# A change to a kernel

A Trainium2 kernel in raw Bass. Each change is traced through the code before it is run; then its result is given, and at the end why.

## The inputs

The reference program's inputs, by name, type and shape:

~~~text
L0_attn_x: float32 [1, 2048, 512]
L0_attn_W_DQ: float32 [128, 512]
L0_attn_W_UQ: float32 [2048, 128]
L0_attn_W_QR: float32 [1024, 128]
L0_attn_W_DKV: float32 [128, 512]
L0_attn_W_UK: float32 [2048, 128]
L0_attn_W_UV: float32 [2048, 128]
L0_attn_W_KR: float32 [64, 512]
L0_attn_W_O: float32 [512, 2048]
L0_ffn_weight: float32 [512, 512]
L0_ffn_lora_A: float32 [8, 16, 512]
L0_ffn_lora_B: float32 [8, 512, 16]
L0_ffn_router_w: float32 [8, 512]
~~~

## The kernel

This version passes the check below. Parts that the changes do not touch are left out, as marked.

~~~python
from contextlib import ExitStack
import concourse.bass as bass
from concourse import mybir
from concourse.alu_op_type import AluOpType as ALU
ACT = mybir.ActivationFunctionType
AX = mybir.AxisListType
F32 = mybir.dt.float32
F32R = mybir.dt.float32r
P = 128
SEQ = 2048
DIM = 512
KC = DIM // P
TILES = SEQ // P
HEADS = 16
LAT = 128
ROT = 64
HALF = ROT // 2
# ... lines 18 to 21 left out
QK_SCALE = (P + ROT) ** -0.5
# ... lines 23 to 25 left out
GROUP = 4
# ... lines 27 to 30 left out
C_ROUTER = C_A + ER
C_KV = C_ROUTER + EXPERTS
C_Q = C_KV + LAT
C_KR = C_Q + LAT
C_ALL = C_KR + 2 * ROT
SMALL = C_Q - C_A
COUPLES = TILES // 2
CT = 2 * P
UNITS = 2 * COUPLES
UHEADS = HEADS // 2
# ... lines 41 to 47 stand in the diff
        eng.wait_ge(sem, count)
def raw(ap):
    return ap.bitcast(F32)
class Persistent:
    def __init__(self, nc, ctx):
        def sb(name, shape, dt):
            return ctx.enter_context(nc.sbuf_tensor(name, shape, dt))
        self.cos = sb("cos", [P, SEQ + CT], F32)
        self.sin = sb("sin", [P, SEQ + CT], F32)
        self.absorb_h = sb("absorb_h", [P, HQ], F32R)
# ... lines 58 to 60 left out
        self.cq_h = sb("cq_h", [P, SEQ + CT], F32R)
        self.cq_l = sb("cq_l", [P, SEQ + CT], F32R)
        self.causal = sb("causal", [P, CT], F32)
        self.ones = sb("ones", [P, 32], F32)
class Top:
    def __init__(self, nc, ctx):
        self.head_rows = ctx.enter_context(nc.sbuf_tensor("head_rows", [P, HQ], F32, side="right"))
        self.sums = ctx.enter_context(nc.sbuf_tensor("sums", [P, 512], F32, side="right"))
        with ExitStack() as lent:
            self.q_h, self.q_l, self.rot_hh, self.rot_l0 = (
                lent.enter_context(nc.sbuf_tensor(name, [P, HQ], F32R, side="right"))
                for name in ("q_h0", "q_l0", "rot_hh0", "rot_l0"))
# ... lines 73 to 75 left out
def prepare(nc, keep, x, w_all, w_uq, w_uk, w_qr, lora_b, cos, sin, keys, values, linear, turned_out):
    ctx = ExitStack()
    with ctx:
        def sb(name, shape, dt=F32):
            return ctx.enter_context(nc.sbuf_tensor(name, shape, dt))
        def ps(name, shape):
            return ctx.enter_context(nc.psum_tensor(name, shape, F32))
        def sem(name):
            return ctx.enter_context(nc.semaphore(name))
        x_all = sb("x_all", [P, TILES, DIM])
        w_stage = sb("w_stage", [P, KC, C_ALL])
        w_h = sb("w_h", [P, KC, C_ALL], F32R)
        w_l = sb("w_l", [P, KC, C_ALL], F32R)
        xn = sb("xn", [P, GROUP, DIM])
        y = sb("y", [P, GROUP, DIM])
        qr_stage = sb("qr_stage", [P, 2 * GT])
        b_stage = sb("b_stage", [P, DIM])
        b_h = sb("b_h", [P, DIM], F32R)
# ... lines 94 to 100 stand in the diff
        turn_l = sb("turn_l", [P, GROUP, P], F32R)
        weighted = sb("weighted", [P, GROUP, ER])
        rot_a = sb("rot_a", [P, GT])
        rot_b = sb("rot_b", [P, GT])
        ident = sb("ident", [P, P])
        prod = [[w_stage[:, 2 * n + m // 2, (m % 2) * 512:(m % 2 + 1) * 512] for m in range(4)] for n in range(2)]
        rot_f = [x_all[:, 8 + 2 * n:10 + 2 * n, :] for n in range(2)]
        rot_hl = [x_all[:, 4 * n:4 * n + 4, :].bitcast(F32R).rearrange("p (w e) n -> p w e n", w=2) for n in range(2)]
        stats = sb("stats", [P, GROUP, 6])
        moments = sb("moments", [P, GROUP, 2])
# ... lines 111 to 151 left out
        y_done = sem("y_done")
        rope_s = sem("rope_s")
        r_scored = sem("r_scored")
        r_read = sem("r_read")
        r_added = sem("r_added")
        r_high, r_low = sem("r_high"), sem("r_low")
        turned_stored = sem("turned_stored")
        keys_out, values_out, y_out = sem("keys_out"), sem("values_out"), sem("y_out")
        uq = x_all[:, 2 * GROUP:3 * GROUP, :].rearrange("p a n -> p (a n)")
        uk = x_all[:, 3 * GROUP:4 * GROUP, :].rearrange("p a n -> p (a n)")
# ... lines 162 to 168 stand in the diff
            def load_x(g, signal):
                sp.dma_start(x_all[:, g * GROUP:(g + 1) * GROUP, :],
                             x[g * GT:(g + 1) * GT, :].rearrange("(a p) n -> p a n", p=P)).then_inc(signal, 16)
            for a in range(GROUP):
                sp.dma_start(x_all[:, a, :], x[a * P:(a + 1) * P, :]).then_inc(x_first[a], 16)
            for c in range(KC):
                sp.dma_start(w_stage[:, c, :], w_all[c * P:(c + 1) * P, :]).then_inc(w_in[c], 16)
            sp.dma_start(uq, w_uq).then_inc(uqk_in, 16)
            sp.dma_start(uk, w_uk).then_inc(uqk_in, 16)
            load_x(1, x_next)
# ... lines 179 to 182 left out
            sp.wait_ge(absorbed, 2)
            load_x(2, x_late)
            sp.wait_ge(x_late, 16)
            load_x(3, x_late)
            def store_rows(g):
                sp.wait_ge(work_used, WORK * g + GROUP)
                sp.dma_start(values[bass.ds(g * GROUP, GROUP), :, :].rearrange("a p n -> p a n"),
                             raw(value_out[:, :, :])).then_inc(values_out, 16)
                sp.wait_ge(rope_s, ROPE * (g + 1))
                out = keys[bass.ds(g * GROUP, GROUP), :, :]
# ... lines 193 to 200 stand in the diff
                sp.dma_start(linear[bass.ds(g * GROUP, GROUP), :, :].rearrange("a p n -> p a n"),
                             y[:, :, :]).then_inc(y_out, 16)
            store_rows(GROUPS - 1)
            for n in range(2):
                sp.wait_ge(r_low, n + 1)
                sp.dma_start(turned_out[n].rearrange("w p n -> p w n"),
                             raw(rot_hl[n]).rearrange("p w e n -> p w (e n)")).then_inc(turned_stored, 16)
            for a in range(GROUP):
                t = (GROUPS - 1) * GROUP + a
                sp.wait_ge(y_done, t + 1)
                sp.dma_start(linear[t], y[:, a, :]).then_inc(y_out, 16)
            sp.wait_ge(turned_stored, 32)
            sp.wait_ge(keys_out, 16 * KEY_STORES * GROUPS)
            sp.wait_ge(values_out, 16 * GROUPS)
            sp.wait_ge(y_out, 16 * (GROUPS - 1 + GROUP))
        @block.gpsimd
        def _(pool):
# ... lines 218 to 222 left out
            for t in (keep.cos, keep.sin, raw(keep.cq_h[:, :]), raw(keep.cq_l[:, :])):
                nc.gpsimd.memset(t[:, SEQ:SEQ + CT], 0.0).then_inc(constants, 1)
# ... lines 225 to 227 left out
            nc.gpsimd.affine_select(out=keep.causal[:, :], in_=keep.causal[:, :], compare_op=ALU.is_ge, fill=0.0,
                                    base=0, pattern=[[1, CT]], channel_multiplier=-1).then_inc(constants, 1)
            nc.gpsimd.memset(keep.ones[:, :], 1.0).then_inc(constants, 1)
        CONSTANTS = 1 + EXPERTS + 4 + 3
        @block.tensor
        def _(pe):
            def absorb():
                pe.wait_ge(uqk_in, 32)
                for h in range(HEADS):
                    mm = pe.matmul(base_ps[:, h // 4, (h % 4) * P:(h % 4 + 1) * P], uq[:, h * P:(h + 1) * P],
                                   uk[:, h * P:(h + 1) * P], start=True, stop=True)
                    if h % 8 == 7:
                        mm.then_inc(absorbed, 1)
            pe.wait_ge(constants, CONSTANTS)
            def turn_x(a, n):
                pe.wait_ge(norm_done, n + a + 1)
                since(pe, turn_used, n + a - 1)
                for c in range(KC):
                    mm = pe.transpose(turn_ps[:, a % 2, c * P:(c + 1) * P], xn[:, a, c * P:(c + 1) * P], ident[:, :])
                mm.then_inc(turned, 1)
            for a in range(GROUP):
                turn_x(a, 0)
            def rotary(n, banks):
                for m in range(4):
                    w, out = slice((4 * n + m) * P, (4 * n + m + 1) * P), banks[:, m // 2, (m % 2) * CT:(m % 2 + 1) * CT]
                    pe.matmul(out, keep.qr_h[:, w], keep.cq_h[:, 0:CT], start=True, stop=False)
                    pe.matmul(out, keep.qr_h[:, w], keep.cq_l[:, 0:CT], start=False, stop=False)
                    mm = pe.matmul(out, keep.qr_l[:, w], keep.cq_h[:, 0:CT], start=False, stop=True)
                mm.then_inc(r_scored, 1)
            def group(g, first=False, last=False):
                for a in range(GROUP):
                    pe.wait_ge(turn_used, GROUP * g + a + 1)
                    since(pe, work_used, WORK * g + (a - 1 if a else 0))
                    n = 0
                    for c in range(KC):
                        if first and a == 0:
                            pe.wait_ge(w_low, c + 1)
                        for xs, ws in ((xt_h, w_h), (xt_l, w_h), (xt_h, w_l)):
                            mm = pe.matmul(work_ps[:, a % 2, 0:SMALL], xs[:, c, a * P:(a + 1) * P],
                                           ws[:, c, C_A:C_Q], start=(n == 0), stop=(n == 3 * KC - 1))
                            n += 1
                    mm.then_inc(worked, 1)
                for k, col in enumerate((C_KV, C_Q, C_KR)):
                    pe.wait_ge(work_used, WORK * g + GROUP + k - 1)
                    n = 0
                    for c in range(KC):
                        for ws, xs in ((w_h, xt_h), (w_l, xt_h), (w_h, xt_l)):
                            mm = pe.matmul(work_ps[:, (GROUP + k) % 2, :], ws[:, c, col:col + P], xs[:, c, :],
                                           start=(n == 0), stop=(n == 3 * KC - 1))
                            n += 1
                    mm.then_inc(worked, 1)
                    if first and k == 0:
                        absorb()
                if first:
                    pe.wait_ge(absorb_split, 2)
                since(pe, y_done, GROUP * g)
# ... lines 284 to 287 left out
                for a in range(GROUP):
                    if last and a == 2:
                        pe.wait_ge(r_read, 8)
                    if a == GROUP - 1:
                        pe.wait_ge(weighted_done, g + 1)
                        pe.wait_ge(work_used, WORK * g + GROUP + 2)
                        for b in range(GROUP):
                            mm = pe.transpose(work_ps[:, 1, b * P:(b + 1) * P], weighted[:, b, :], ident[:, :])
                        mm.then_inc(lora_turned, 1)
                    n = 0
                    for c in range(KC):
                        for xs, ws in ((xt_h, w_h), (xt_l, w_h), (xt_h, w_l)):
                            mm = pe.matmul(base_ps[:, a, :], xs[:, c, a * P:(a + 1) * P], ws[:, c, 0:DIM],
                                           start=(n == 0), stop=False)
                            n += 1
                mm.then_inc(based, 1)
# ... lines 304 to 307 left out
                if first:
# ... lines 309 to 317 left out
            group(0, first=True)
# ... lines 319 to 321 left out
        @block.scalar
        def _(act):
            def deviations(g):
                act.wait_ge(var_done, g + 1)
                since(act, rstd_done, g)
# ... lines 327 to 343 left out
            def group(g, first=False, last=False):
                since(act, values_out, 16 * g)
# ... lines 346 to 348 left out
                since(act, keys_out, 16 * KEY_STORES * g)
                act.wait_ge(worked, WORK * g + GROUP + 1)
                nc.scalar.copy(key_out[:, :, 0:P],
# ... lines 352 to 354 left out
                if first:
                    for half in range(2):
                        act.wait_ge(absorbed, half + 1)
                        nc.scalar.copy(keep.absorb_h[:, half * HW:(half + 1) * HW],
# ... lines 359 to 361 left out
                if first:
# ... lines 363 to 378 left out
                since(act, y_out, 16 * g)
# ... lines 380 to 382 left out
            group(0, first=True)
# ... lines 384 to 386 left out
        @block.vector
        def _(dve):
            tiles_seen = dve.alloc_register("tiles_seen")
            dve.reg_mov(tiles_seen, GROUP)
            def statistics(g, first=False):
                for a in range(GROUP):
                    if first:
# ... lines 394 to 410 left out
            def turn_x(a, n):
                dve.wait_ge(turn_high, n + a + 1)
                cols = slice(a * P, (a + 1) * P)
# ... lines 414 to 418 left out
            statistics(0, first=True)
# ... lines 420 to 428 left out
            def group(g, first=False, last=False):
                for a in range(GROUP):
                    dve.wait_ge(work_high, (WORK - 1) * g + a + 1)
                    nc.vector.tensor_copy(small[:, a, :], work_ps[:, a % 2, 0:ER + EXPERTS])
                    nc.vector.tensor_tensor(value_out[:, a, P:SV], work_ps[:, a % 2, C_KV - C_A:SMALL],
                                            value_out[:, a, 0:P], ALU.subtract).then_inc(work_used, 1)
                dve.wait_ge(work_high, (WORK - 1) * g + GROUP + 1)
                nc.vector.tensor_tensor(key_out[:, :, P:2 * P], work_ps[:, 0, :].rearrange("p (a t) -> p a t", a=GROUP),
                                        key_out[:, :, 0:P], ALU.subtract).then_inc(work_used, 1)
# ... lines 438 to 441 left out
                expo, best, second, rest = rt[1:]
# ... lines 443 to 454 left out
                then(nc.vector.scalar_tensor_tensor(out=rest[:, :, :], in0=best[:, :, :], scalar=-3.0e38, in1=logits,
                                                    op0=ALU.mult, op1=ALU.add))
                then(nc.vector.tensor_reduce(r1[:, :], rest[:, :, :], AX.X, ALU.max))
                then(nc.vector.tensor_tensor(second[:, :, :], rest[:, :, :], most, ALU.is_equal))
                then(nc.vector.tensor_tensor(rest[:, :, :], second[:, :, :], ranks, ALU.mult))
                then(nc.vector.tensor_reduce(r1[:, :], rest[:, :, :], AX.X, ALU.max))
                then(nc.vector.tensor_tensor(second[:, :, :], rest[:, :, :], most, ALU.is_equal))
                then(nc.vector.tensor_tensor(rest[:, :, :], best[:, :, :], second[:, :, :], ALU.add))
                dve.wait_ge(router_e, g + 1)
                then(nc.vector.tensor_tensor(rest[:, :, :], rest[:, :, :], expo[:, :, :], ALU.mult))
                then(nc.vector.tensor_reduce(r1[:, :], rest[:, :, :], AX.X, ALU.add))
                then(nc.vector.reciprocal(r1[:, :], r1[:, :]))
                nc.vector.scalar_tensor_tensor(out=rw[:, :, :], in0=rest[:, :, :], scalar=LORA_SCALE, in1=most,
# ... lines 468 to 475 left out
                if first:
                    for half in range(2):
                        dve.wait_ge(absorb_high, half + 1)
                        cols = slice(half * HW, (half + 1) * HW)
# ... lines 480 to 484 left out
                if first:
                    dve.wait_ge(rest_in, 48)
                dve.wait_ge(worked, WORK * g + WORK)
                nc.vector.tensor_tensor(rot_a[0:ROT, :], work_ps[0:ROT, 0, :], keep.cos[0:ROT, bass.ds(g * GT, GT)],
                                        ALU.mult).then_inc(rope_s, 1)
                nc.vector.tensor_tensor(rot_b[0:ROT, :], work_ps[ROT:P, 0, :], keep.sin[ROT:P, bass.ds(g * GT, GT)],
                                        ALU.mult).then_inc(work_used, 1)
                dve.wait_ge(work_used, WORK * (g + 1))
                nc.vector.tensor_tensor(rot_a[0:HALF, :], rot_a[0:HALF, :], rot_b[0:HALF, :],
                                        ALU.subtract).then_inc(rope_s, 1)
                nc.vector.tensor_tensor(rot_a[HALF:ROT, :], rot_a[HALF:ROT, :], rot_b[HALF:ROT, :],
# ... lines 496 to 504 stand in the diff
                    nc.vector.tensor_tensor(b_l[:, :], b_stage[:, :], b_h[:, :], ALU.subtract).then_inc(rest_low, 1)
                    dve.wait_ge(rest_high, 2)
                    nc.vector.tensor_tensor(keep.qr_l[:, :], qr_stage[:, :], keep.qr_h[:, :], ALU.subtract).then_inc(rest_low, 1)
                    dve.wait_ge(x_next, 16)
                if not last:
                    if not first:
                        dve.wait_ge(x_late, 16 * g)
                    statistics(g + 1)
                    inverses(g + 1)
# ... lines 514 to 529 left out
            def turn_queries(n, banks):
                dve.wait_ge(r_scored, n + 1)
                cos, sin = (w[:, 0:CT].unsqueeze(1).to_broadcast([P, 2, CT]) for w in (keep.cos, keep.sin))
                even, odd = (banks[:, eo, :].rearrange("p (g t) -> p g t", g=2) for eo in range(2))
                for out, rows, angle in zip(prod[n], (even, odd, even, odd), (cos, sin, sin, cos)):
                    nc.vector.tensor_tensor(out.rearrange("p (g t) -> p g t", g=2), rows, angle, ALU.mult).then_inc(r_read, 1)
# ... lines 536 to 543 left out
            group(0, first=True)
# ... lines 545 to 547 left out
FULL, CORNER, LATE = range(3)
class Unit:
    def __init__(self, couple, par, added):
        self.couple, self.par = couple, par
        self.added = added
# ... lines 553 to 557 left out
def sweep(eng, pair):
    def two(t, unit, k, prev):
        pair(t, unit, k, 0, FULL, prev)
        pair(t + 1, unit, k + 1, 1, FULL, FULL)
    def units(m, before, added, prev):
        for par in range(2):
            unit = Unit(m, par, added + par * (4 * m + 2))
            t = before + par * (2 * m + 2)
            pair(t, unit, 2 * m, 0, CORNER, prev)
            pair(t + 1, unit, 2 * m + 1, 1, LATE, CORNER)
            prev = LATE
            if not (isinstance(m, int) and m == 0):
                two(t + 2, unit, 0, LATE)
                prev = FULL
                if not (isinstance(m, int) and m == 1):
                    with eng.Fori(1, m) as n:
                        two(t + 2 + 2 * n, unit, 2 * n, FULL)
    units(0, 0, 0, None)
    units(1, 4, 4, LATE)
    done, adds = eng.alloc_register("pairs_done"), eng.alloc_register("adds_done")
    eng.reg_mov(done, 12)
    eng.reg_mov(adds, 16)
    with eng.Fori(2, COUPLES - 1) as m:
        units(m, eng.snap(done, min_val=12, max_val=PAIRS), eng.snap(adds, min_val=16, max_val=2 * PAIRS), FULL)
        eng.reg_add(done, done, 4 * m + 4)
        eng.reg_add(adds, adds, 8 * m + 4)
    before = PAIRS - 4 * COUPLES
# ... lines 585 to 591 stand in the diff
        def sb(name, shape, dt=F32):
            return ctx.enter_context(nc.sbuf_tensor(name, shape, dt))
        def sem(name):
            return ctx.enter_context(nc.semaphore(name))
        key_slot = [sb(f"key_slot{n}", [P, SK], F32R) for n in range(2)]
        value_slot = [sb(f"value_slot{n}", [P, SV], F32R) for n in range(2)]
        q_h = [top.q_h, sb("q_h1", [P, HQ], F32R)]
        q_l = [top.q_l, sb("q_l1", [P, HQ], F32R)]
        rot_hh = [top.rot_hh, sb("rot_hh1", [P, HQ], F32R)]
        rot_l0 = [top.rot_l0, sb("rot_l01", [P, HQ], F32R)]
        prob = [sb(f"prob{n}", [P, HW]) for n in range(2)]
        prob_h = [sb(f"prob_h{n}", [P, HW], F32R) for n in range(2)]
        prob_l = [sb(f"prob_l{n}", [P, HW], F32R) for n in range(2)]
        total = [top.total, sb("total1", [P, HQ])]
        head_rows, sums = top.head_rows, top.sums
# ... lines 607 to 609 left out
        early_sums = sb("early_sums", [EARLY * UHEADS, CT])
        score_ps = ctx.enter_context(nc.psum_tensor("score_ps", [P, 2, HW], F32))
        out_ps = ctx.enter_context(nc.psum_tensor("out_ps", [P, 4, 512], F32))
        zeroed = sem("zeroed")
        keys_in, values_in = sem("keys_in"), sem("values_in")
        scored = sem("scored")
        exp_done = sem("exp_done")
        bounded = sem("bounded")
        clipped = sem("clipped")
        high_done = sem("high_done")
        begun = sem("begun")
        summed = sem("summed")
        split = sem("split")
        weighed = sem("weighed")
        out_read = sem("out_read")
        q_scored = sem("q_scored")
        q_high = sem("q_high")
        q_split = sem("q_split")
        r_scored = sem("r_scored")
        r_read = sem("r_read")
        r_step = sem("r_step")
        passed = sem("passed")
        scattered = sem("scattered")
        first_scattered = sem("first_scattered")
        summed_up = sem("summed_up")
        sums_read = sem("sums_read")
        weights_in = sem("weights_in")
        early_in, inverted, inverses_out = sem("early_in"), sem("inverted"), sem("inverses_out")
        heads_stored, sums_stored = sem("heads_stored"), sem("sums_stored")
# ... lines 639 to 649 stand in the diff
            def pair(t, unit, k, slot, kind, prev):
                loaded = 16 * t
                if not isinstance(t, int):
                    sp.reg_mov(loads_before, loaded)
                    loaded = sp.snap(loads_before, min_val=0, max_val=16 * PAIRS)
                since(sp, scored, 2 * (t - 1))
                since(sp, keys_in, loaded)
                sp.dma_start(raw(key_slot[slot][:, :]), one_of(keys, k)).then_inc(keys_in, 16)
                since(sp, weighed, 2 * (t - 1))
                since(sp, values_in, loaded)
                sp.dma_start(raw(value_slot[slot][:, :]), one_of(values, k)).then_inc(values_in, 16)
            sweep(sp, pair)
            sp.wait_ge(heads_stored, 16 * (UNITS - 1))
            sp.wait_ge(sums_stored, 16 * (UNITS - 1))
            sp.wait_ge(weights_in, 32)
            sp.wait_ge(inverses_out, 16)
# ... lines 666 to 672 stand in the diff
                pool.wait_ge(sums_read, n + 1)
                pool.dma_start(one_of(sums_out, n).rearrange("(q g) t -> q (g t)", g=2),
                               sums[0:P:32, :]).then_inc(sums_stored, 16)
            queries = pool.alloc_register("queries")
            pool.reg_mov(queries, 3)
            def during(n, par, first=False, has_next=True, has_second=True):
                if has_next:
                    since(pool, passed, 16 * n)
                    pool.wait_ge(q_scored, queries)
                    pool.reg_add(queries, queries, 2)
                    gather(pool, n + 1, 1 - par, scattered)
                if not first:
                    store(n - 1)
                if has_second:
                    pool.wait_ge(r_step, 4 * n + 4)
                    pool.dma_start(turned[bass.ds(n + 2, 1), :, :, :].rearrange("a w p n -> p (a w) n"),
                                   raw(rot_hl[:, :, :, :]).rearrange("p w e n -> p w (e n)")).then_inc(passed, 16)
            during(0, 0, first=True)
# ... lines 691 to 697 left out
            pool.wait_ge(scored, 2 * (PAIRS - 2 * COUPLES) + 1)
# ... lines 699 to 704 left out
        @block.tensor
        def _(pe):
            def latent(couple, heads, half):
                tokens = bass.ds(couple * CT, CT)
                for h in range(HH):
                    head = heads * UHEADS + half * HH + h
                    w, out = slice(head * P, (head + 1) * P), score_ps[:, half, h * CT:(h + 1) * CT]
                    pe.matmul(out, keep.absorb_h[:, w], keep.cq_h[:, tokens], start=True, stop=False)
                    pe.matmul(out, keep.absorb_h[:, w], keep.cq_l[:, tokens], start=False, stop=False)
                    mm = pe.matmul(out, keep.absorb_l[:, w], keep.cq_h[:, tokens], start=False, stop=True)
                mm.then_inc(q_scored, 1)
            def rotary(couple, heads):
                tokens = bass.ds(couple * CT, CT)
                for n in range(4):
                    w = slice((4 * heads + n) * P, (4 * heads + n + 1) * P)
                    out = out_ps[:, 2 + n // 2, (n % 2) * CT:(n % 2 + 1) * CT]
                    pe.matmul(out, keep.qr_h[:, w], keep.cq_h[:, tokens], start=True, stop=False)
                    pe.matmul(out, keep.qr_h[:, w], keep.cq_l[:, tokens], start=False, stop=False)
                    mm = pe.matmul(out, keep.qr_l[:, w], keep.cq_h[:, tokens], start=False, stop=True)
                mm.then_inc(r_scored, 1)
            def sum_up(par, bank):
                for q in range(4):
                    mm = pe.matmul(bank[q * 32:(q + 1) * 32, :], keep.ones[:, :],
# ... lines 728 to 734 stand in the diff
                        return heads[:, half * HH:(half + 1) * HH, P:CT]
                    return buffer[:, half * HW + c * 512:half * HW + (c + 1) * 512]
                for c in range(1 if kind == LATE else 2):
                    out = score_ps[:, half, c * 512:(c + 1) * 512]
# ... lines 739 to 747 stand in the diff
                first = kind == CORNER
                for c in range(2):
                    if turned_before is not None:
                        pe.wait_ge(r_read, 4 * turned_before + 2 * c + 2)
                    out = out_ps[:, 2 * half + c, :]
                    cols = slice(c * 512, (c + 1) * 512)
                    p_h, p_l = prob_h[half][:, cols], prob_l[half][:, cols]
                    if kind == LATE:
                        out = out.rearrange("p (h t) -> p h t", t=CT)[:, :, P:CT]
                        cols = slice(c * 256, (c + 1) * 256)
                        p_h, p_l = (p[half][:, cols].rearrange("p (h t) -> p h t", t=P) for p in (prob_h, prob_l))
                    pe.matmul(out, high, p_h, start=first, stop=False)
                    pe.matmul(out, high, p_l, start=False, stop=False)
                    mm = pe.matmul(out, low, p_h, start=False, stop=last)
                mm.then_inc(weighed, 1)
# ... lines 763 to 768 stand in the diff
                    since(pe, scattered, 16 * SPREADS * n)
                if kind == LATE and unit.has_next:
                    pe.wait_ge(q_split, 2 * n + 3)
                since(pe, exp_done, 2 * t - 1)
                scores(0, par, slot, kind)
                if prev in (LATE, FULL):
                    pe.wait_ge(values_in, 16 * t)
                    weigh(t - 1, 0, 1 - slot, prev, kind == CORNER)
                if kind == LATE and unit.has_next:
                    pe.wait_ge(q_split, 2 * n + 4)
                since(pe, exp_done, 2 * t)
                scores(1, par, slot, kind)
                if prev is not None:
                    if prev == CORNER:
                        since(pe, out_read, 2 * n)
                    weigh(t - 1, 1, 1 - slot, prev, kind == CORNER, n if prev == CORNER and unit.has_second else None)
                if kind == CORNER:
                    if prev is not None:
                        pe.wait_ge(summed, unit.added)
                        pe.wait_ge(out_read, 2 * n - 1)
                        sum_up(1 - par, out_ps[:, 0, :])
                    if unit.has_next:
                        for half in range(2):
                            pe.wait_ge(exp_done, 2 * t + 1 + half)
                            latent(unit.next_couple, 1 - par, half)
                    pe.wait_ge(values_in, 16 * (t + 1))
                    since(pe, sums_read, n)
                    weigh(t, 0, slot, CORNER, False)
                    if unit.has_second:
                        since(pe, out_read, 2 * n)
# ... lines 799 to 805 stand in the diff
                weigh(PAIRS - 1, half, 1, FULL, True)
            pe.wait_ge(exp_done, 2 * PAIRS)
            pe.wait_ge(summed, 2 * (PAIRS - UNITS))
            sum_up(1, score_ps[:, 0, 0:512])
        @block.scalar
        def _(act):
            def latent_high(unit, par, half):
                act.wait_ge(q_scored, 2 * unit + half + 1)
                nc.scalar.copy(q_h[par][:, half * HW:(half + 1) * HW], score_ps[:, half, :]).then_inc(q_high, 1)
            def read_out(unit, half):
                if half == 0:
                    since(act, heads_stored, 16 * unit)
                nc.scalar.copy(head_rows[:, half * HW:(half + 1) * HW],
                               out_ps[:, 2 * half:2 * half + 2, :]).then_inc(out_read, 1)
            def read_sums(n, bank):
                act.wait_ge(summed_up, n + 1)
                since(act, sums_stored, 16 * n)
                nc.scalar.copy(sums[:, :], bank[:, 0:512]).then_inc(sums_read, 1)
            def pair(t, unit, k, slot, kind, prev):
                n, par = unit.n, unit.par
                width = HW // 2 if kind == LATE else HW
                def exponential(half):
                    act.wait_ge(scored, 2 * t + half + 1)
                    since(act, split, 2 * t + half - 1)
                    if kind == LATE:
                        act.wait_ge(begun, 2 * n + half + 1)
                    if kind == FULL:
                        act.wait_ge(summed, unit.added + 2 * k + half + 1)
                    if kind == CORNER and prev is not None:
                        act.wait_ge(summed, unit.added + half - 1)
                    nc.scalar.activation(prob[half][:, 0:width], score_ps[:, half, 0:width], ACT.Exp,
                                         scale=QK_SCALE).then_inc(exp_done, 1)
                def high(half):
                    act.wait_ge(clipped, 2 * t + half + 1)
                    since(act, weighed, 2 * t + half - 1)
                    nc.scalar.copy(prob_h[half][:, 0:width], prob[half][:, 0:width]).then_inc(high_done, 1)
                def begin(half):
                    since(act, summed_up, n - 1)
                    act.wait_ge(clipped, 2 * t + half + 1)
                    nc.scalar.copy(total[par][:, half * HW:(half + 1) * HW], prob[half][:, :]).then_inc(begun, 1)
                if kind != CORNER:
                    for half in range(2):
                        exponential(half)
                        high(half)
                    return
                exponential(0)
                if prev is not None:
                    act.wait_ge(weighed, 2 * t - 1)
                    read_out(n - 1, 0)
                high(0)
                exponential(1)
                begin(0)
                high(1)
                if prev is not None:
                    read_sums(n - 1, out_ps[:, 0, :])
                    act.wait_ge(weighed, 2 * t)
# ... lines 862 to 870 left out
            for half in range(2):
                act.wait_ge(weighed, 2 * PAIRS - 1 + half)
                read_out(UNITS - 1, half)
            read_sums(UNITS - 1, score_ps[:, 0, :])
        @block.vector
        def _(dve):
            def latent_low(unit, par, half):
                dve.wait_ge(q_high, 2 * unit + half + 1)
                cols = slice(half * HW, (half + 1) * HW)
                nc.vector.tensor_tensor(q_l[par][:, cols], score_ps[:, half, :], q_h[par][:, cols],
                                        ALU.subtract).then_inc(q_split, 1)
            def turn(n, couple):
                dve.wait_ge(r_scored, n + 1)
                tokens = bass.ds(couple * CT, CT)
                cos, sin = (w[:, tokens].unsqueeze(1).to_broadcast([P, 2, CT]) for w in (keep.cos, keep.sin))
                even, odd = (out_ps[:, 2 + eo, :].rearrange("p (g t) -> p g t", g=2) for eo in range(2))
                for out, rows, angle in zip(prod, (even, even, odd, odd), (cos, sin, sin, cos)):
                    nc.vector.tensor_tensor(out[:, :].rearrange("p (g t) -> p g t", g=2), rows, angle,
# ... lines 889 to 893 left out
            def split_turned(n):
                since(dve, passed, 16 * n)
# ... lines 896 to 900 left out
            def by_head(half, kind):
                tokens = P if kind == LATE else CT
                return prob[half][:, 0:HH * tokens].rearrange("p (h t) -> p h t", t=tokens)
            def clip(t, n, half, kind):
                p = prob[half][:, 0:HH * (P if kind == LATE else CT)]
                dve.wait_ge(exp_done, 2 * t + half + 1)
                if kind == FULL:
# ... lines 908 to 910 left out
                dve.wait_ge(bounded, 4 * n + (2 if kind == LATE else 0) + half + 1)
# ... lines 912 to 914 left out
            def add(t, par, half, kind):
                sums = total[par][:, half * HW:(half + 1) * HW].rearrange("p (h t) -> p h t", t=CT)
                sums = sums[:, :, P if kind == LATE else 0:CT]
                dve.wait_ge(clipped, 2 * t + half + 1)
                nc.vector.tensor_tensor(sums, sums, by_head(half, kind), ALU.add).then_inc(summed, 1)
            def low(t, half, kind):
                p, p_h, p_l = (b[half][:, 0:HH * (P if kind == LATE else CT)] for b in (prob, prob_h, prob_l))
                dve.wait_ge(high_done, 2 * t + half + 1)
                nc.vector.tensor_tensor(p_l, p, p_h, ALU.subtract).then_inc(split, 1)
            def pair(t, unit, k, slot, kind, prev):
                n, par = unit.n, unit.par
                clip(t, n, 0, kind)
                if prev == LATE:
                    dve.wait_ge(begun, 2 * n if kind == CORNER else 2 * n + 2)
                if prev == FULL:
                    dve.wait_ge(summed, unit.added - 2 if kind == CORNER else unit.added + 2 * k)
                if prev in (LATE, FULL):
                    add(t - 1, 1 - par if kind == CORNER else par, 1, prev)
                low(t, 0, kind)
                clip(t, n, 1, kind)
                if kind == LATE:
                    dve.wait_ge(begun, 2 * n + 1)
                if kind == FULL:
                    dve.wait_ge(summed, unit.added + 2 * k + 1)
                if kind != CORNER:
                    add(t, par, 0, kind)
                low(t, 1, kind)
# ... lines 942 to 947 left out
                if unit.has_second:
                    if kind == LATE and isinstance(unit.couple, int) and unit.couple == 0:
                        add_turned(n)
                        split_turned(n)
                    if kind == FULL and prev == LATE:
                        add_turned(n)
                    if kind == FULL and isinstance(k, int) and k == 1:
                        split_turned(n)
                if not unit.has_next and kind == FULL and isinstance(k, int) and k == 1:
# ... lines 957 to 962 left out
            add(PAIRS - 1, 1, 1, FULL)
def combine(nc, top, x, heads_in, sums_in, inverses, linear, out):
    ctx = ExitStack()
    with ctx:
        def sb(name, shape, dt=F32):
            return ctx.enter_context(nc.sbuf_tensor(name, shape, dt))
        def sem(name):
            return ctx.enter_context(nc.semaphore(name))
        SCALED, SPLIT = (4, 7), (10, 13)
        late_sums = sb("late_sums", [(UNITS - EARLY) * UHEADS, CT])
        merged_h = sb("merged_h", [P, HEADS, DIM], F32R)
        merged_l = sb("merged_l", [P, HEADS, DIM], F32R)
        rows = [sb(f"rows{n}", [P, HEADS, P]) for n in range(2)]
# ... lines 976 to 983 left out
        sum_ps = ctx.enter_context(nc.psum_tensor("sum_ps", [P, 2, DIM], F32))
# ... lines 985 to 1004 left out
        block = ctx.enter_context(nc.Block())
# ... lines 1006 to 1009 left out
        @block.sync
        def _(sp):
            def load_rows(t, par):
                since(sp, rows_split, 2 * (t - 1))
                tokens = slice(par * P, (par + 1) * P)
                for half in range(2):
                    unit, heads = bass.ds(t - par + half, 1), slice(half * UHEADS, (half + 1) * UHEADS)
                    sp.dma_start(rows[par][:, heads, :], heads_in[unit, :, :].rearrange(
                        "a p (h t) -> (a p) h t", t=CT)[:, :, tokens]).then_inc(rows_in[par], 16)
# ... lines 1019 to 1021 left out
            def load_rest(t, par):
                since(sp, finished, t - 1)
# ... lines 1024 to 1049 left out
        @block.gpsimd
# ... lines 1051 to 1059 left out
        @block.tensor
        def _(pe):
            for h in range(HEADS):
                since(pe, merge_split, h - 3)
                pe.matmul(merge_ps[:, h % 4, :], top.uv[:, h, :], top.wo[:, h, :], start=True, stop=True).then_inc(merged, 1)
            def couple(n, first=False):
                for par in range(2):
                    t = 2 * n + par
                    since(pe, times[par], n)
                    for half in range(2):
                        pe.wait_ge(rows_split, 2 * t + half + 1)
                        for h in range(half * UHEADS, (half + 1) * UHEADS):
                            if first and par == 0:
# ... lines 1073 to 1075 left out
                            mm = pe.matmul(sum_ps[:, par, :], rows_l[par][:, h, :], merged_h[:, h, :],
                                           start=False, stop=(h == HEADS - 1))
                    mm.then_inc(projected[par], 1)
            couple(0, first=True)
            with pe.Fori(1, COUPLES) as n:
                couple(n)
        @block.scalar
        def _(act):
            def high_half(t, par, half):
                heads = slice(half * UHEADS, (half + 1) * UHEADS)
                act.wait_ge(scaled, 2 * t + half + 1)
                nc.scalar.copy(rows_h[par][:, heads, :], rows[par][:, heads, :]).then_inc(rows_high, 1)
            def high_rows(t, par, n):
                since(act, projected[par], n)
                for half in range(2):
                    high_half(t, par, half)
            def gates(par, n):
                act.wait_ge(gate_in[par], 32 * (n + 1))
                since(act, times[par], n)
# ... lines 1095 to 1107 left out
        @block.vector
        def _(dve):
            def scale_half(par, n, half):
                heads = slice(half * UHEADS, (half + 1) * UHEADS)
                dve.wait_ge(rows_in[par], 32 * (n + 1))
                dve.wait_ge(scale_spread[par], n + 1)
                nc.vector.tensor_tensor(rows[par][:, heads, :], rows[par][:, heads, :], scale[par][:, heads, :],
                                        ALU.mult).then_inc(scaled, 1)
            def split_half(t, par, half):
                heads = slice(half * UHEADS, (half + 1) * UHEADS)
                dve.wait_ge(rows_high, 2 * t + half + 1)
                nc.vector.tensor_tensor(rows_l[par][:, heads, :], rows[par][:, heads, :], rows_h[par][:, heads, :],
# ... lines 1120 to 1128 left out
            def finish(t, par, n):
                dve.wait_ge(projected[par], n + 1)
                dve.wait_ge(gated, t + 1)
                since(dve, stored[par], 16 * n)
# ... lines 1133 to 1160 left out
def program(nc, x, w_all, w_uq, w_uk, w_qr, lora_b, w_uv, w_o, cos, sin, out):
    keys = nc.dram_tensor("keys", [TILES, P, SK], F32, kind="Internal").ap()
    values = nc.dram_tensor("values", [TILES, P, SV], F32, kind="Internal").ap()
    linear = nc.dram_tensor("linear", [TILES, P, DIM], F32, kind="Internal").ap()
    heads_rows = nc.dram_tensor("heads_rows", [UNITS, P, HQ], F32, kind="Internal").ap()
    sums = nc.dram_tensor("sums_rows", [UNITS, UHEADS, CT], F32, kind="Internal").ap()
    inverses = nc.dram_tensor("inverses", [UNITS, UHEADS, CT], F32, kind="Internal").ap()
# ... lines 1168 to 1175 left out
def layout(L0_attn_x, L0_attn_W_DQ, L0_attn_W_UQ, L0_attn_W_QR, L0_attn_W_DKV, L0_attn_W_UK, L0_attn_W_UV,
# ... lines 1177 to 1184 left out
    w_qr = L0_attn_W_QR.reshape(2, 4, 2, HALF, 2, LAT).transpose(5, 0, 4, 2, 1, 3).reshape(LAT, 2 * GT)
    inv_freq = np.float32(10000.0) ** (-np.arange(0, ROT, 2, dtype=np.float32) / np.float32(ROT))
    angle = np.tile(inv_freq[:, None] * np.arange(SEQ, dtype=np.float32)[None, :], (P // HALF, 1))
# ... lines 1188 to 1194 left out
def kernel(**inputs):
# ... lines 1196 to 1200 left out
    args = [nc.dram_tensor(n, a.shape, mybir.dt.from_np(a.dtype), kind="ExternalInput").ap() for n, a in arrays.items()]
    args.append(nc.dram_tensor("out", (SEQ, DIM), F32, kind="ExternalOutput").ap())
# ... lines 1203 to 1205 left out
~~~

## The check

Each version is built for the chip and then run in the instruction-level simulator with its race detector on. The run must end, and the outputs must be finite and agree with the reference within bounds. A version can fail by a data race, a semaphore race, a deadlock, NaN or inf, wrong values, a read of memory that it has not written, or a refusal by the build. The simulator fills memory that was never written with NaN and refuses most reads of bytes that still belong to an earlier tile.

## Change 1, to the kernel above

~~~diff
--- before.py
+++ after.py
@@ -41,7 +41,7 @@
 HQ = UHEADS * CT
 HW = HQ // 2
 HH = UHEADS // 2
-SK = 3 * P
+SK = 4 * P
 SV = 2 * P
 def since(eng, sem, count):
     if not isinstance(count, int) or count > 0:
@@ -94,7 +94,7 @@
         b_l = sb("b_l", [P, DIM], F32R)
         xt_h = sb("xt_h", [P, KC, GT], F32R)
         xt_l = sb("xt_l", [P, KC, GT], F32R)
-        key_out = sb("key_out", [P, GROUP, SK], F32R)
+        key_out = sb("key_out", [P, GROUP, 3 * P], F32R)
         value_out = sb("value_out", [P, GROUP, SV], F32R)
         small = sb("small", [P, GROUP, ER + EXPERTS])
         turn_h = sb("turn_h", [P, GROUP, P], F32R)
@@ -162,7 +162,7 @@
         WORK = GROUP + 3
         ROUTER = 15
         ROPE = 5
-        KEY_STORES = 5
+        KEY_STORES = 9
         block = ctx.enter_context(nc.Block())
         @block.sync
         def _(sp):
@@ -193,8 +193,10 @@
                 sp.dma_start(out[:, :, 0:2 * P].rearrange("a p n -> p a n"),
                              raw(key_out[:, :, 0:2 * P])).then_inc(keys_out, 16)
                 for n in range(4):
-                    rows = out[:, (n // 2) * ROT:(n // 2 + 1) * ROT, 2 * P:SK].rearrange("a (f e) n -> e f a n", e=2)
-                    sp.dma_start(rows[n % 2], raw(key_out[n * HALF:(n + 1) * HALF, :, 2 * P:SK])).then_inc(keys_out, 16)
+                    for block in (2, 3):
+                        to = (n // 2) ^ (block - 2)
+                        rows = out[:, to * ROT:(to + 1) * ROT, block * P:(block + 1) * P].rearrange("a (f e) n -> e f a n", e=2)
+                        sp.dma_start(rows[n % 2], raw(key_out[n * HALF:(n + 1) * HALF, :, 2 * P:3 * P])).then_inc(keys_out, 16)
             with sp.Fori(0, GROUPS - 1) as g:
                 store_rows(g)
                 sp.wait_ge(y_done, GROUP * (g + 1))
@@ -496,9 +498,9 @@
                                         ALU.add).then_inc(rope_s, 1)
                 dve.wait_ge(rope_s, ROPE * g + 3)
                 turned_keys = rot_a[0:ROT, :].rearrange("p (a t) -> p a t", a=GROUP)
-                nc.vector.tensor_copy(key_out[0:ROT, :, 2 * P:SK], turned_keys).then_inc(rope_s, 1)
+                nc.vector.tensor_copy(key_out[0:ROT, :, 2 * P:3 * P], turned_keys).then_inc(rope_s, 1)
                 dve.wait_ge(rope_s, ROPE * g + 4)
-                nc.vector.tensor_tensor(key_out[ROT:P, :, 2 * P:SK], turned_keys, key_out[0:ROT, :, 2 * P:SK],
+                nc.vector.tensor_tensor(key_out[ROT:P, :, 2 * P:3 * P], turned_keys, key_out[0:ROT, :, 2 * P:3 * P],
                                         ALU.subtract).then_inc(rope_s, 1)
                 if first:
                     dve.wait_ge(rest_high, 1)
@@ -585,7 +587,7 @@
     units(COUPLES - 1, before, 2 * before - 2 * (UNITS - 2), FULL)
 PAIRS = 2 * COUPLES * (COUPLES + 1)
 EARLY = UNITS - 2
-SPREADS = 3
+SPREADS = 4
 def attend(nc, keep, top, keys, values, turned, w_uv, w_o, heads_out, sums_out, inverses):
     ctx = ExitStack()
     with ctx:
@@ -639,11 +641,16 @@
         block = ctx.enter_context(nc.Block())
         def one_of(ap, n):
             return ap[bass.ds(n, 1), :, :].rearrange("a p n -> (a p) n")
+        def chunks(ap):
+            return ap.rearrange("r (h c n) -> r h c n", h=2, c=2)
         def gather(eng, n, par, signal):
             mine = turned[bass.ds(n, 1), :, :, :]
-            for to, rows, part in ((rot_hh, 0, 0), (rot_hh, ROT, 0), (rot_l0, 0, 1)):
-                eng.dma_start(raw(to[par][rows:rows + ROT, :]).rearrange("r (q n) -> r q n", q=4),
-                               mine[:, part, :, :].rearrange("a (q f) (e n) -> (f e) (a q) n", q=4, e=2)).then_inc(signal, 16)
+            for rows in (0, ROT):
+                eng.dma_start(raw(rot_hh[par][rows:rows + ROT, :]).rearrange("r (q n) -> r q n", q=4),
+                               mine[:, 0, :, :].rearrange("a (q f) (e n) -> (f e) (a q) n", q=4, e=2)).then_inc(signal, 16)
+            for c in range(2):
+                eng.dma_start(chunks(raw(rot_l0[par][c * ROT:(c + 1) * ROT, :]))[:, :, c, :],
+                               mine[:, 1, :, :].rearrange("a (h c f) (e n) -> c (f e) (a h) n", h=2, c=2, e=2)[c]).then_inc(signal, 16)
         @block.sync
         def _(sp):
             loads_before = sp.alloc_register("loads_before")
@@ -666,7 +673,9 @@
         @block.gpsimd
         def _(pool):
             for n in range(2):
-                nc.gpsimd.memset(raw(rot_l0[n][ROT:P, :]), 0.0).then_inc(zeroed, 1)
+                for c in range(2):
+                    rest = slice((1 - c) * ROT, (2 - c) * ROT)
+                    nc.gpsimd.memset(chunks(raw(rot_l0[n][rest, :]))[:, :, c, :], 0.0).then_inc(zeroed, 1)
             def store(n):
                 pool.wait_ge(out_read, 2 * n + 2)
                 pool.dma_start(one_of(heads_out, n), head_rows[:, :]).then_inc(heads_stored, 16)
@@ -728,7 +737,7 @@
                                    total[par][:, q * 512:(q + 1) * 512], start=True, stop=True)
                 mm.then_inc(summed_up, 1)
             def scores(half, par, slot, kind):
-                key_high, key_low, key_rot = (key_slot[slot][:, n * P:(n + 1) * P] for n in range(3))
+                key_high, key_low, *key_rot = (key_slot[slot][:, n * P:(n + 1) * P] for n in range(4))
                 def columns(buffer, c):
                     if kind == LATE:
                         heads = buffer[:, :].rearrange("p (h t) -> p h t", t=CT)
@@ -739,9 +748,47 @@
                     pe.matmul(out, key_high, columns(q_h[par], c), start=True, stop=False)
                     pe.matmul(out, key_high, columns(q_l[par], c), start=False, stop=False)
                     pe.matmul(out, key_low, columns(q_h[par], c), start=False, stop=False)
-                    pe.matmul(out, key_rot, columns(rot_hh[par], c), start=False, stop=False)
-                    mm = pe.matmul(out, key_rot, columns(rot_l0[par], c), start=False, stop=True)
+                    pe.matmul(out, key_rot[0], columns(rot_hh[par], c), start=False, stop=False)
+                    if kind == LATE:
+                        lows = columns(rot_l0[par], c)
+                        for n in range(2):
+                            mm = pe.matmul(out[:, n * CT:(n + 1) * CT].rearrange("p (h t) -> p h t", t=P), key_rot[n],
+                                           lows[:, 2 * n:2 * n + 2, :], start=False, stop=n == 1)
+                    else:
+                        mm = pe.matmul(out, key_rot[c], columns(rot_l0[par], c), start=False, stop=True)
                 mm.then_inc(scored, 1)
+            ROWS = (slice(0, ROT), slice(ROT, P))
+            def half_scores(half, par, slot, crossed):
+                key_high, key_low, *key_rot = (key_slot[slot][:, n * P:(n + 1) * P] for n in range(4))
+                blocks = [(key_high, key_high, q_h), (key_high, key_high, q_l), (key_low, key_low, q_h)]
+                if crossed:
+                    blocks.append((key_rot[1], key_rot[0], rot_hh))
+                else:
+                    blocks += [(key_rot[0], key_rot[1], rot_hh), (key_rot[0], key_rot[1], rot_l0)]
+                for n, (upper, lower, moving) in enumerate(blocks):
+                    for r, keys_of in enumerate((upper, lower)):
+                        c = 1 - r if crossed else r
+                        mm = pe.matmul(score_ps[:, half, c * 512:(c + 1) * 512], keys_of[ROWS[r], :],
+                                       moving[par][ROWS[r], half * HW + c * 512:half * HW + (c + 1) * 512],
+                                       start=n == 0 and not crossed, stop=n == len(blocks) - 1 and crossed)
+                if crossed:
+                    mm.then_inc(scored, 1)
+            def half_weigh(t, half, slot, kind, crossed):
+                if not crossed:
+                    pe.wait_ge(values_in, 16 * (t + 1))
+                    pe.wait_ge(split, 2 * t + half + 1)
+                high, low = value_slot[slot][:, 0:P], value_slot[slot][:, P:SV]
+                for n, (values_of, weights) in enumerate(((high, prob_h), (high, prob_l), (low, prob_h))):
+                    for r in range(2):
+                        c = 1 - r if crossed else r
+                        out = out_ps[:, 2 * half + c, :]
+                        moving = weights[half][ROWS[r], c * 512:(c + 1) * 512]
+                        if kind == LATE:
+                            out = out.rearrange("p (h t) -> p h t", t=CT)[:, :, P:CT]
+                            moving = weights[half][ROWS[r], c * CT:(c + 1) * CT].rearrange("p (h t) -> p h t", t=P)
+                        mm = pe.matmul(out, values_of[ROWS[r], :], moving, start=False, stop=False)
+                if crossed:
+                    mm.then_inc(weighed, 1)
             def weigh(t, half, slot, kind, last, turned_before=None):
                 pe.wait_ge(split, 2 * t + half + 1)
                 high, low = value_slot[slot][:, 0:P], value_slot[slot][:, P:SV]
@@ -763,6 +810,13 @@
             def pair(t, unit, k, slot, kind, prev):
                 n, par = unit.n, unit.par
                 pe.wait_ge(keys_in, 16 * (t + 1))
+                if kind == FULL:
+                    for half in range(2):
+                        since(pe, exp_done, 2 * t - 1 + half)
+                        for crossed in (False, True):
+                            half_scores(half, par, slot, crossed)
+                            half_weigh(t - 1, half, 1 - slot, prev, crossed)
+                    return
                 if kind == CORNER:
                     pe.wait_ge(q_split, 2 * n + 2)
                     pe.wait_ge(first_scattered, 16 * SPREADS)
@@ -799,7 +853,7 @@
                         rotary(unit.couple + 1, par)
             latent(0, 0, 0)
             latent(0, 0, 1)
-            pe.wait_ge(zeroed, 2)
+            pe.wait_ge(zeroed, 4)
             sweep(pe, pair)
             pe.wait_ge(values_in, 16 * PAIRS)
             for half in range(2):
~~~

### Trace

1. The hunks, in order.
- `SK` goes from 3P to 4P: the DRAM tensor `keys` becomes [16, 128, 512] and each `key_slot` 2048 B per partition.
- `key_out` keeps 3P columns.
- `KEY_STORES` goes from 5 to 9; semaphore `keys_out`.
- `store_rows` stores the rotary block twice, into blocks 2 and 3.
- The two DVE writes of `key_out` spell 3P instead of SK.
- `SPREADS` goes from 3 to 4; `gather` splits the `rot_l0` load in two.
- The `rot_l0` memsets become four; `zeroed` is waited at 4.
- `scores` picks `key_rot[c]` for the low product.
- New `half_scores` and `half_weigh` use 64-row operands on score banks (half, c) and `out_ps` banks 2*half+c.
- `pair` on PE takes an early return for FULL.

2. Key stores. `to = (n // 2) ^ (block - 2)`: in block 2, n=0,1 (high rows) go to rows 0..63 and n=2,3 (remainders) to 64..127; in block 3 this is swapped. Each DMA covers 32 even or odd rows over 4 tiles × 128 columns, and the source `key_out[n*HALF:(n+1)*HALF, :, 2P:3P]` is [32, 4, 128] too. Every one of the 128 × 512 words of a tile is therefore written. Counts: 1 + 4·2 = 9 per group, so the final wait is 16·9·4 = 576, and `since(act, keys_out, 16 * KEY_STORES * g)` needs all nine before `key_out` is rewritten. Could `for block in (2, 3)` overwrite the `nc.Block()` that the decorators use? It is assigned inside `store_rows`, so it is local there.

3. Gather and zeroes. HQ is 8·256 = 2048, viewed as h=2, c=2, n=512. For c=0 the data goes to rows 0..63, columns 0..511 and 1024..1535; for c=1 to rows 64..127, columns 512..1023 and 1536..2047. Source row index (h c f) gives q = 2h+c, matching the old column place q·512. Memset c=0 takes rows 64..127 of chunk 0; c=1 takes rows 0..63 of chunk 1. These are exactly the complement, disjoint from the DMAs, so nothing is left unwritten and no write overlaps. Four memsets meet `pe.wait_ge(zeroed, 4)`; 2+2 DMAs meet 16·`SPREADS` = 64 per unit.

4. `scores` for CORNER. For c=0, `key_rot[0]` holds high keys in rows 0..63 against the low query, and remainders against zeros. For c=1, `key_rot[1]` holds remainders in rows 0..63 against zeros, and high keys in 64..127 against the low query. Both give high·low. For LATE, `lows` is [128, 4, 128]; n=0 takes heads 0,1 (columns 0..511 of the half, chunk 0) and n=1 heads 2,3 (chunk 1), and the output columns are n·256 onward. Does the first 256-column product with `stop=False` matter? The Trainium skill, on PSUM, says `last_mm` has no observable effect, and the unit of couple 0 already reads columns whose last matmul was CORNER with `last` False.

5. `half_scores` arithmetic. Uncrossed: r=0 adds rows 0..63 into c=0, r=1 rows 64..127 into c=1. Crossed swaps c. So each bank receives both row halves of high·q_h, high·q_l and low·q_h. Rotary, bank 0: uncrossed `key_rot[0]` rows 0..63 (high) with rot_hh and rot_l0; crossed r=1 `key_rot[0]` rows 64..127 (remainder) with rot_hh. Bank 1: uncrossed `key_rot[1]` rows 64..127 (high), with rot_l0 there holding chunk 1; crossed r=0 `key_rot[1]` rows 0..63 (remainder). All three products appear once. `start=n == 0 and not crossed` opens each bank once; crossed matmuls only add.

6. `half_weigh`. For half 0, uncrossed adds token rows 0..63 to bank 0 and 64..127 to bank 1; crossed does the other two. For prev=LATE the moving columns are c·256, viewed [64, 2, 128], into the P:CT columns, as `weigh` does. The groups in `out_ps` were opened by CORNER with `start=first`; FULL never weighs a unit's last pair, since that falls to the next CORNER or the tail, so `stop=False` is consistent.

7. Waits lost by the early return. The old FULL path used `keys_in`, `exp_done` 2t-1 and 2t, `values_in` 16t, and `split`. The new path has `since(pe, exp_done, 2 * t - 1 + half)`, `values_in` 16(t-1+1) = 16t and `split` 2(t-1)+half+1. The `q_split`, `out_read` and `r_read` waits were tied to CORNER, LATE or prev CORNER, and prev of FULL is LATE or FULL. Nothing is lost.

8. Deadlock. `scored` 2t+1 now follows the wait on `split` 2t-1. Take t=6 (couple 1, unit par 0, first FULL, prev LATE at t=5): split 11 needs `low(5,0)`, which needs high_done 11, which needs clipped 11 and weighed 9; weighed 9 came from PE pair 5. For half 1, split 12 needs exp_done 12, from scored 12, also pair 5. Does anything in pair 5 need scored 13? ACT finishes `high(1)` of pair 5 before `exponential(0)` of pair 6, and DVE's `low(5,1)` follows `add(5,...,0)`, which waits `begun`, not pair 6. The middle trips have the same distance with summed counts, and at the tail `weigh(PAIRS-1, ...)` waits on `split` of a pair that PE has already scored. No cycle is visible.

9. PSUM bank rule between row tiles. The skill on PSUM says different row tiles may not access one bank at the same time. Within a phase r=0 and r=1 always hold different c, so different banks (one half is 4 KiB, two banks). Uncrossed r=1 writes score bank 1 last; crossed r=0 writes bank 1 next, after six weigh matmuls on `out_ps`. Can they overlap? The TensorE text says matmuls start and end in program order. Row tile 0 must run its three weigh products after the score products; the uncrossed r=1 score is issued before those and r=1's own weigh products must end before the crossed score on that tile. The same spacing holds for `out_ps`: six to eight score matmuls lie between uncrossed and crossed weighing. From crossed to the next uncrossed work the half changes, so the banks do too. This closes in time, though no semaphore stands there, which leaves some risk if the checker wants one.

10. Release of buffers. `mm.then_inc(scored, 1)` sits on the last crossed matmul only. Since matmuls complete in program order, the increment covers the other row tile and the uncrossed phase. SP reloads a key slot at `scored` 2(t-1) and a value slot at `weighed` 2(t-1), both still after the last reader. ACT's `high` waits weighed 2t+half-1, covering all readers of `prob_h`; DVE's `low` follows through `high_done`.

11. Operand rules. Stationary [64, 128] and moving [64, 512] start at partitions 0 or 64, both operands alike, which are allowed row positions; outputs start at partition 0. Whether the builder takes F32R row tiles the skill does not say against: it only notes F32R forces col_grp, and here all 128 columns are used. Space: `key_slot` grows 1024 B per partition in total; the allocations in the omitted lines prevent a total.

12. Forecast. Data, counts and waits all agree. The riskiest new access is the crossed write by the other row tile into a bank that the uncrossed phase just wrote; the interposed call `half_weigh(t - 1, half, 1 - slot, prev, crossed)` with in-order matmuls closes it. Should it fail, a bank conflict would come first, then a build refusal over space. The version is expected to pass.

Verdict before the run: it passes the check (chance of passing: 77 in 100).

### Result

The version failed with a data race.

~~~text
PsumBankConflict: PSUM bank conflict (core 0): PE WRITE(score_ps) and the earlier PE WRITE(score_ps) both use PSUM bank 1, partitions 0-31, and nothing orders them: the earlier instruction is PE instruction #1002 and engine PE is only synchronized with PE instructions through #980. PSUM collision: two Tensor Engine matmuls from different row tiles (stationary operands at SBUF partitions 64 and 0, tiling mode 64x128) write the same PSUM bank quadrant (partitions 0-127 and 0-127) without ordering. The PE array runs different row tiles of one tiling mode concurrently; on trn2 this is NRT error 1004 (PSUM_COLLISION) at 4 or more fp32 columns per matmul and silently wrong sums at 1-2 columns.
Prior Instruction I-2551 :  PE Matmult out=[dt.float32@score_ps_set+512:[[2048, 128], [1, 512]]] in=[dt.float32r@rot_l0_set+131584:[[2048, 64], [1, 512]], dt.float32r@key_slot0_set+33152:[[512, 64], [1, 128]]] start_tensor_calc=False stop_tensor_calc=False tile_size=(64, 128) tile_position=(64, 0) 
Current Instruction I-2560 :  PE Matmult out=[dt.float32@score_ps_set+512:[[2048, 128], [1, 512]]] in=[dt.float32r@q_h0_set+512:[[2048, 64], [1, 512]], dt.float32r@key_slot0_set:[[512, 64], [1, 128]]] start_tensor_calc=False stop_tensor_calc=False tile_size=(64, 128) tile_position=(0, 0) 
~~~

## Trying a fix

Step 9 dismissed this hazard. I-2551, PE #1002, is the last uncrossed score product: `key_rot[1]` and `rot_l0` from partition 64, into score bank 1. I-2560, the first crossed product `key_high` with `q_h`, writes that bank from partition 0. PE is synchronized only through #980, and six weigh products between them complete no wait. `c = 1 - r if crossed else r` hands each bank to the other row tile, and issue order does not keep row tiles apart. `half_weigh` has the same slip on `out_ps`. Each crossed phase needs a PE wait on the completion of its uncrossed phase. Two new semaphores supply this and leave `scored` and `weighed` alone. The whole-row `scores` and `weigh` increment them as well, once per half, so that 2t+half+1 fits every pair.

~~~diff
--- before.py
+++ after.py
@@ -616,4 +616,6 @@
         keys_in, values_in = sem("keys_in"), sem("values_in")
         scored = sem("scored")
+        straight_scored = sem("straight_scored")
+        straight_weighed = sem("straight_weighed")
         exp_done = sem("exp_done")
         bounded = sem("bounded")
@@ -748,5 +750,7 @@
                     pe.matmul(out, key_high, columns(q_h[par], c), start=True, stop=False)
                     pe.matmul(out, key_high, columns(q_l[par], c), start=False, stop=False)
-                    pe.matmul(out, key_low, columns(q_h[par], c), start=False, stop=False)
+                    counted = pe.matmul(out, key_low, columns(q_h[par], c), start=False, stop=False)
+                    if c == 0:
+                        counted.then_inc(straight_scored, 1)
                     pe.matmul(out, key_rot[0], columns(rot_hh[par], c), start=False, stop=False)
                     if kind == LATE:
@@ -759,5 +763,7 @@
                 mm.then_inc(scored, 1)
             ROWS = (slice(0, ROT), slice(ROT, P))
-            def half_scores(half, par, slot, crossed):
+            def half_scores(t, half, par, slot, crossed):
+                if crossed:
+                    pe.wait_ge(straight_scored, 2 * t + half + 1)
                 key_high, key_low, *key_rot = (key_slot[slot][:, n * P:(n + 1) * P] for n in range(4))
                 blocks = [(key_high, key_high, q_h), (key_high, key_high, q_l), (key_low, key_low, q_h)]
@@ -772,8 +778,9 @@
                                        moving[par][ROWS[r], half * HW + c * 512:half * HW + (c + 1) * 512],
                                        start=n == 0 and not crossed, stop=n == len(blocks) - 1 and crossed)
+                mm.then_inc(scored if crossed else straight_scored, 1)
+            def half_weigh(t, half, slot, kind, crossed):
                 if crossed:
-                    mm.then_inc(scored, 1)
-            def half_weigh(t, half, slot, kind, crossed):
-                if not crossed:
+                    pe.wait_ge(straight_weighed, 2 * t + half + 1)
+                else:
                     pe.wait_ge(values_in, 16 * (t + 1))
                     pe.wait_ge(split, 2 * t + half + 1)
@@ -788,6 +795,5 @@
                             moving = weights[half][ROWS[r], c * CT:(c + 1) * CT].rearrange("p (h t) -> p h t", t=P)
                         mm = pe.matmul(out, values_of[ROWS[r], :], moving, start=False, stop=False)
-                if crossed:
-                    mm.then_inc(weighed, 1)
+                mm.then_inc(weighed if crossed else straight_weighed, 1)
             def weigh(t, half, slot, kind, last, turned_before=None):
                 pe.wait_ge(split, 2 * t + half + 1)
@@ -805,5 +811,7 @@
                         p_h, p_l = (p[half][:, cols].rearrange("p (h t) -> p h t", t=P) for p in (prob_h, prob_l))
                     pe.matmul(out, high, p_h, start=first, stop=False)
-                    pe.matmul(out, high, p_l, start=False, stop=False)
+                    counted = pe.matmul(out, high, p_l, start=False, stop=False)
+                    if c == 0:
+                        counted.then_inc(straight_weighed, 1)
                     mm = pe.matmul(out, low, p_h, start=False, stop=last)
                 mm.then_inc(weighed, 1)
@@ -815,5 +823,5 @@
                         since(pe, exp_done, 2 * t - 1 + half)
                         for crossed in (False, True):
-                            half_scores(half, par, slot, crossed)
+                            half_scores(t, half, par, slot, crossed)
                             half_weigh(t - 1, half, 1 - slot, prev, crossed)
                     return
~~~

Each crossed wait counts every increment issued before it, including its uncrossed phase's last matmul, and later increments follow the wait. Neither wait needs another engine, so no new cycle arises. Reuse by the next pair is ordered already: scores through `exp_done`, weighing through `weighed`, `high_done` and `split`. The counts reach 288 in two more semaphores. What remains is a fault that the conflict hid, such as a value error, or a limit on registers that the new waits meet. Chance of passing: 83 in 100.

The patched version passed the check.

The pass confirms that the order on `score_ps` cures the reported conflict; nothing was run on a chip. The `half_weigh` wait was not tested alone, though its banks swap the same way in the code. Nearly all of the change stays. Each crossed phase gives up its overlap with its own uncrossed phase, on both row tiles. The printed code shows no further place to mend.

## Why change 1 failed

The Trainium skill's PSUM page decides it: different row tiles may not access one bank at the same time, and software must synchronize them. Before the change every product in `scores` and `weigh` took all 128 rows, so no second row tile existed and queue order was enough.

On a chip, overlapping writes give error 1004 at this width. Whether six interposed matmuls leave an overlap is not settled.

The trace in hindsight. Step 9 found the exact pair, then wrote "This closes in time, though no semaphore stands there". It took in-order start and end of matmuls as an order on bank access, though the PSUM rule it cited leaves synchronization to software. Listing the semaphore between `half_scores(..., False)` and `half_scores(..., True)` would have shown none on the first call's writes: `scored` was incremented only `if crossed`.

Its "six to eight" is loose: exactly eight score matmuls part uncrossed from crossed weighing. Its "the half changes, so the banks do too" is true of the next phase but does not cover the same half of the next pair, where the waits printed before the patch do give an order. Step 12 then repeated in-order matmuls as the closing line, although step 9 had admitted the risk.

Step 8 has a slip that does not change its conclusion: `weighed` 9 comes from PE pair 4, a CORNER that weighs its own half 0 by `weigh(t, 0, slot, CORNER, False)`. Pair 5 brings `weighed` to 10.

To carry over. When full-height matmuls are split into row tiles and two of these, in one tiling mode, write one PSUM bank quadrant, look for an explicit PE drain between them or for a semaphore incremented by the first tile's last matmul into that bank, or by a later one, and waited on, directly or through another engine, before the other row tile writes that bank; issue order and interposed matmuls do not count as that order.
